# A change to a kernel

A Trainium2 kernel in raw Bass. Each change is traced through the code before it is run; then its result is given, and at the end why.

## The inputs

The reference program's inputs, by name, type and shape:

~~~text
L0_attn_x: float32 [16, 256, 128]
L0_attn_Wq: float32 [128, 128]
L0_attn_bq: float32 [128]
L0_attn_Wk: float32 [128, 32]
L0_attn_bk: float32 [32]
L0_attn_Wv: float32 [128, 32]
L0_attn_bv: float32 [32]
L0_attn_Wo: float32 [128, 128]
L0_attn_bo: float32 [128]
L0_ffn_gate_w: float32 [8, 128]
L0_ffn_experts_gate_up: float32 [8, 352, 128]
L0_ffn_experts_down: float32 [8, 128, 176]
L0_ffn_shared_gate_w: float32 [352, 128]
L0_ffn_shared_up_w: float32 [352, 128]
L0_ffn_shared_down_w: float32 [128, 352]
L0_ffn_shared_expert_gate_w: float32 [1, 128]
L1_attn_W_DQ: float32 [128, 32]
L1_attn_b_DQ: float32 [32]
L1_attn_W_UQ: float32 [32, 1024]
L1_attn_b_UQ: float32 [1024]
L1_attn_W_DKV: float32 [128, 32]
L1_attn_b_DKV: float32 [32]
L1_attn_W_UK: float32 [32, 1024]
L1_attn_b_UK: float32 [1024]
L1_attn_W_UV: float32 [32, 1024]
L1_attn_b_UV: float32 [1024]
L1_attn_W_QR: float32 [32, 256]
L1_attn_b_QR: float32 [256]
L1_attn_W_KR: float32 [128, 32]
L1_attn_b_KR: float32 [32]
L1_attn_W_O: float32 [1024, 128]
L1_attn_b_O: float32 [128]
L1_ffn_W1: float32 [128, 32]
L1_ffn_b1: float32 [32]
L1_ffn_W2: float32 [32, 8]
L1_ffn_b2: float32 [8]
L1_ffn_Wa: float32 [8, 128, 512]
L1_ffn_Wb: float32 [8, 512, 128]
~~~

## The kernel

This version passes the check below. Parts that the changes do not touch are left out, as marked.

~~~python
from collections import namedtuple
from contextlib import ExitStack
import numpy as np
import concourse.bass as bass
from concourse import mybir
F32 = mybir.dt.float32
F32R = mybir.dt.float32r
I32 = mybir.dt.int32
ALU = mybir.AluOpType
ACT = mybir.ActivationFunctionType
AX = mybir.AxisListType
P = 128
# ... lines 13 to 17 left out
NC = NT // TPC
# ... lines 19 to 35 left out
def wait(eng, sem, value, start=0):
# ... lines 37 to 51 left out
SMALL = dict(wqs=GQ0 * P, wks=P, wv=NKV0 * HD0, bqk=GQ0 + 1, bvb=NKV0 * HD0, wo=H, bo=H, masks=8, w1=RH1, b1=1, w2=E1, b2=E1,
             diag=NB, rev=E1, wdqs=P, wkap=DC1 + DR1, wckv=DC1, b1q=1, b1k=1, bckv=DC1, bo1=H, gw=GC, eps=1, ident=P, ones=P,
# ... lines 54 to 57 left out
def program(nc, a, out, stages):
    ctx = ExitStack()
    with ctx:
        def sb(name, shape, dt=F32):
            return ctx.enter_context(nc.sbuf_tensor(name, shape, dt))
        def sems(prefix, which):
            return names({n: ctx.enter_context(nc.semaphore(f"{prefix}_{n}")) for n in which.split()})
        PS = ctx.enter_context(nc.psum_tensor("PS", [P, 8, 512], F32))
        def bank(k, n=1):
            return PS[:, k:k + n, :].rearrange("p b n -> p (b n)")
# ... lines 68 to 75 left out
        RSTD, NBIAS = LN[:, 4, :], LN[:, 5, :]
        experts_at = nc.sbuf_base
        WG = [sb(f"WG{i}", [P, MT0 * P], F32R) for i in range(2)]
        WU = [sb(f"WU{i}", [P, MT0 * P], F32R) for i in range(2)]
        WD = [sb(f"WD{i}", [P, MT0, H], F32R) for i in range(2)]
        SEL = sb("SEL", [P, 2 * P], F32R)
        H3 = sb("H3", [P, MT0 * P - 2 * P], F32R)
        WTS = sb("WTS", [P, NT * P], F32R)
        ar_at = nc.sbuf_base
        AR = sb("AR", [P, 7936])
        XTR = nc.alloc_sbuf_tensor_at("XTR", [P, NT * P], F32R, offset=xt_at)
        XF = nc.alloc_sbuf_tensor_at("XF", [P, NT * P], F32, offset=xt_at + 4 * NT * P)
        BSA = nc.alloc_sbuf_tensor_at("BSA", [P, NH1 * P], F32R, offset=ar_at + 4 * 6144)
        ZW = nc.alloc_sbuf_tensor_at("ZW", [P, E1, 2, 2, FF1], F32R, offset=experts_at)
        SL = nc.alloc_sbuf_tensor_at("SL", [P, TOP1, 2, 2, FF1], F32R, offset=ar_at)
        RAWZ = nc.alloc_sbuf_tensor_at("RAWZ", [P, 6, 2, FF1], F32, offset=ar_at)
        assert 4 * E1 * 4 * FF1 <= ar_at - experts_at
        rr_at = nc.sbuf_base
        RR = sb("RR", [P, 2048], F32R)
        RRF = nc.alloc_sbuf_tensor_at("RRF", [P, 2048], F32, offset=rr_at)
        sm_base = nc.sbuf_base
        SM = sb("SM", [P, 4352])
        IDX = sb("IDX", [P, NB * TOP1], I32)
        sm_at = [0]
        def small(n):
            sm_at[0] += n
            assert sm_at[0] <= 4352
            return SM[:, sm_at[0] - n:sm_at[0]]
        G = sems("all", "x_in0 x_in1 x_in2 x_in3 small_in raw_in split stats_new zeroed table out_done")
        T = {}
        for name, n in SMALL.items():
            T[name] = small(n)
        T = names(T)
        va_at = sm_at[0]
        small(768)
        CBB = small(H)
        small(-sm_at[0] % 8)
        small(NH1 * P)
        BSB = nc.alloc_sbuf_tensor_at("BSB", [P, NH1 * P], F32R, offset=sm_base + 4 * (sm_at[0] - NH1 * P))
        WKAP2, B1K2, POWER = small(P), small(1), small(1)
        cg = small(2 * H)
# ... lines 117 to 122 stand in the diff
                "z_hi z_lo z_lo2 pooled r_pe r_act r_dve idx sel_u sel_d u_pe gelu h_hi h_lo z_pe sum back x_half x_new")
        BOTH = ("stats_done dve_chain m_chain r_chain rstd_in xn tr xt kv qh qs v s_pe smax mm mt qs2 st_pe "
                "exp av os ot ao aot_pe aot out x_new st_new zero xb")
        kinds = {"f0": FFN0, "f1": FFN1, "a0": BOTH + " k_chain kx q qx ks",
                 "a1": "m_chain r_chain kv qh qs v s_pe smax mm mt qs2 st_pe exp av os ot ao aot_pe aot out x_new zero xb kl kp_pe kp_hi "
                       "kp_lo raw_in blank prep_pe prep_hi prep_lo prep_copy"}
        N = sems("next", "chain ln var rstd xn tr xt")
        SEMS = {kind: sems(kind, which) for kind, which in kinds.items() if kind in stages}
        ST = [SEMS[kind] for kind in stages]
        tiles0, runs = MT0 * NC, {"f0": NC, "f1": NB, "a0": NB, "a1": NB}
        TOTAL = {
            "f0": dict({x: NC for x in "xna tr xt xhi xlo lg_pe lg_dve acc_copied back x_new st_new".split()},
                       **{x: tiles0 for x in "g_pe u_pe silu prod gated h_hi h_lo down".split()},
                       **{x: NC // 2 for x in "wt_pe wt_hi wt_lo".split()},
                       xn=0, w_pe=2 * NC, stats_done=1, rstd_in=1, nbias=1, p_max=1, p_exp=2, w_all=1),
            "f1": dict({x: NC for x in "xn xna tr pl xhi xlo".split()}, **{x: NB for x in "sum back x_half x_new".split()},
                       **{x: TOP1 * NB for x in "sel_u sel_d u_pe gelu z_pe".split()}, **{f"z_in{e}": 64 for e in range(4)},
                       h_hi=6 * NB, h_lo=6 * NB, z_hi=E1, z_lo=6, z_lo2=1, pooled=1, nbias=1,
                       stats_done=1, rstd_in=1, sub=1, r_pe=3, r_act=2, r_dve=1, idx=1),
            "a0": {}, "a1": {}}
        links = {}
        def counts(n):
            kind = stages[n]
            again = stages[:n].count(kind)
            assert not again or kind in ("f0", "f1")
            total = dict(TOTAL[kind])
            for x in kinds[kind].split():
                if x not in total and again:
                    total[x] = links.get((kind, x), 0)
            return names({x: again * total.get(x, 0) for x in kinds[kind].split()})
        def x_done(n):
            if n == 0:
                return G.stats_new, NC
            return ST[n - 1].st_new, counts(n - 1).st_new + runs[stages[n - 1]]
        def early(n):
            return n + 1 < len(stages) and stages[n + 1] in ("a1", "f1") and stages[n] in ("f1", "a1")
        def normed_before(n):
            return sum(runs[stages[j]] for j in range(n) if early(j))
        turned_before = normed_before
        MV = LN[:, 2:4, :].rearrange("p k t -> p (k t)").rearrange("p (t k) -> p t k", k=2)
        def next_stats(v, n, b, src):
# ... lines 164 to 174 left out
            g.wait_ge(N.ln, normed_before(n) + b + 1)
            g.tensor_scalar(LN[:, 5, ts], MV[:, ts, 1], EPS, None, ALU.add).then_inc(N.var, 1)
            g.wait_ge(N.var, normed_before(n) + b + 1)
            g.tensor_tensor(RSTD[:, ts], LN[:, 5, ts], POWER.to_broadcast([P, TPB]), ALU.pow).then_inc(N.rstd, 1)
        def next_normed(v, n, b, src):
            v.wait_ge(N.rstd, normed_before(n) + b + 1)
            wait(v, N.tr, b, turned_before(n))
            for t in range(TPB):
                k = slice(b * TPB + t, b * TPB + t + 1)
                last = v.tensor_scalar(XNB[:, t:t + 1, :], src[:, t:t + 1, :], MV[:, k, 0], RSTD[:, k], ALU.subtract, ALU.mult)
            last.then_inc(N.xn, 1)
        TAIL = {}
        def norm_dve(n):
            S, D = ST[n], counts(n)
            v = nc.vector
            sem, count = x_done(n)
            v.wait_ge(sem, count)
            ch = Chain(v, S.dve_chain, D.dve_chain)
            me, mo, ve, vo = STAT[:, :, 1], STAT[:, :, 4], STAT[:, :, 2], STAT[:, :, 5]
            ch.link(v.tensor_tensor(LN[:, 0, :], me, mo, ALU.add))
            ch.link(v.tensor_tensor(LN[:, 1, :], me, mo, ALU.subtract))
            ch.link(v.scalar_tensor_tensor(LN[:, 1, :], LN[:, 1, :], H / 4.0, LN[:, 1, :], ALU.mult, ALU.mult))
            ch.link(v.tensor_tensor(LN[:, 2, :], ve, vo, ALU.add))
            v.tensor_tensor(LN[:, 2, :], LN[:, 1, :], LN[:, 2, :], ALU.add).then_inc(S.stats_done, 1)
            v.wait_ge(S.rstd_in, D.rstd_in + 1)
            ch.link(v.reciprocal(RSTD, LN[:, 3, :]))
            ch.link(v.scalar_tensor_tensor(NBIAS, LN[:, 0, :], -0.5, RSTD, ALU.mult, ALU.mult))
            links[(stages[n], "dve_chain")] = ch.n
            def chunk_step(c, u):
                wait(v, S.tr, c - 1, D.tr)
                for t in range(TPC):
                    k = c * TPC + t
                    last = v.tensor_scalar(XN[:, u, t:t + 1, :], X[:, bass.ds(k, 1), :], RSTD[:, bass.ds(k, 1)],
                                           NBIAS[:, bass.ds(k, 1)], ALU.mult, ALU.add)
                last.then_inc(S.xn, 1)
            by_parity(v, chunk_step)
        def norm_pe(n):
            S, D = ST[n], counts(n)
            pe = nc.tensor
            def chunk_step(c, u):
                pe.wait_ge(S.xn, D.xn + c + 1)
                wait(pe, S.xt, c - 1, D.xt)
# ... lines 217 to 222 stand in the diff
            act = nc.scalar
            act.wait_ge(S.stats_done, D.stats_done + 1)
            act.activation(LN[:, 3, :], LN[:, 2, :], ACT.Sqrt, scale=1.0 / H, bias=T.eps).then_inc(S.rstd_in, 1)
            def chunk_step(c, u):
                act.wait_ge(S.tr, D.tr + c + 1)
                act.activation(XT[:, bass.ds(c * 512, 512)], bank(u), ACT.Copy).then_inc(S.xt, 1)
            by_parity(act, chunk_step)
        PREP_IN = stages.index("a1") - 1
        POOL = T.pool
        XTC = XT[:, 0:1024].rearrange("p (u n) -> p u n", u=2)
        LG = AR[:, 0:NT * GC].rearrange("p (t e) -> p t e", t=NT)
        ar = lambda o, n: AR[:, o:o + n]
        o = NT * GC
        PR = ar(o, NT * E0).rearrange("p (t e) -> p t e", t=NT)
        EQ = ar(o + 256, NT * E0).rearrange("p (t e) -> p t e", t=NT)
        OH = ar(o + 512, NT * E0).rearrange("p (t e) -> p t e", t=NT)
        P2 = ar(o + 768, NT * E0).rearrange("p (t e) -> p t e", t=NT)
        T1 = ar(o + 1024, NT)
        T2 = ar(o + 1056, NT)
        SG = ar(o + 1088, NT)
        WALL = ar(o + 1120, NT * NG0).rearrange("p (t e) -> p t e", t=NT)
        o2 = o + 1408
        SIL = ar(o2, 1024).rearrange("p (u n) -> p u n", u=2)
        PRD = ar(o2 + 1024, 1024).rearrange("p (u n) -> p u n", u=2)
        GAT = ar(o2 + 2048, 1024).rearrange("p (u n) -> p u n", u=2)
        ACC = ar(o2 + 3072, 512)
        HH = [RR[:, 0:512], RR[:, 512:1024], H3[:, 0:512]]
        HL = [RR[:, 1024:1536], RR[:, 1536:2048], H3[:, 512:1024]]
        def bc(x, n):
            return x.unsqueeze(2).to_broadcast([P, NT, n])
        SHARED = (E0 * I0) // P
        def w_count(c, m):
            return 2 * c + m // SHARED + 1
        def on_act(n):
            return TPC if n == 0 else TPC // 2
        def f0_norm_dve(n):
            S, D = ST[n], counts(n)
            v = nc.vector
            sem, count = x_done(n)
            v.wait_ge(sem, count)
            ch = Chain(v, S.dve_chain, D.dve_chain)
# ... lines 264 to 272 left out
            links[(stages[n], "dve_chain")] = ch.n
            v.wait_ge(S.nbias, D.nbias + 1)
            def normed(c):
                if on_act(n) == TPC:
                    return
                wait(v, S.tr, c - 1, D.tr)
                for t in range(on_act(n), TPC):
                    k = c * TPC + t
                    last = v.tensor_scalar(XN[:, c % 2, t, :], X[:, k, :], RSTD[:, k:k + 1], NBIAS[:, k:k + 1], ALU.mult, ALU.add)
                last.then_inc(S.xn, 1)
            def low(c):
                v.wait_ge(S.xhi, D.xhi + c + 1)
                v.tensor_tensor(XLO[:, c * 512:(c + 1) * 512], bank(c % 4), XHI[:, c * 512:(c + 1) * 512].bitcast(F32),
                                ALU.subtract).then_inc(S.xlo, 1)
            def logits(c):
                v.wait_ge(S.lg_pe, D.lg_pe + c + 1)
                v.tensor_copy(LG[:, c * TPC:(c + 1) * TPC, :],
                              bank(4 + c % 4)[:, 0:TPC * GC].rearrange("p (t e) -> p t e", t=TPC)).then_inc(S.lg_dve, 1)
            normed(0)
            normed(1)
            for c in range(NC):
                low(c)
                if c + 2 < NC:
                    normed(c + 2)
                if c > 0:
                    logits(c - 1)
            logits(NC - 1)
        def f0_norm_pe(n):
            S, D = ST[n], counts(n)
            pe = nc.tensor
            def turn(c):
                if on_act(n) < TPC:
                    pe.wait_ge(S.xn, D.xn + c + 1)
                pe.wait_ge(S.xna, D.xna + c + 1)
                wait(pe, S.xlo, c - 3, D.xlo)
                for t in range(TPC):
                    last = pe.transpose(bank(c % 4)[:, t * P:(t + 1) * P], XN[:, c % 2, t, :], ident)
                last.then_inc(S.tr, 1)
            def logits(c):
                pe.wait_ge(S.xt, D.xt + c + 1)
                wait(pe, S.lg_dve, c - 3, D.lg_dve)
                for t in range(TPC):
# ... lines 315 to 325 stand in the diff
            act.wait_ge(S.stats_done, D.stats_done + 1)
            act.activation(LN[:, 3, :], LN[:, 2, :], ACT.Sqrt, scale=1.0 / H, bias=T.eps).then_inc(S.rstd_in, 1)
            act.wait_ge(S.nbias, D.nbias + 1)
            def normed(c):
                wait(act, S.tr, c - 1, D.tr)
                for t in range(on_act(n)):
                    k = c * TPC + t
                    last = act.activation(XN[:, c % 2, t, :], X[:, k, :], ACT.Identity, scale=RSTD[:, k:k + 1],
                                          bias=NBIAS[:, k:k + 1])
                last.then_inc(S.xna, 1)
            normed(0)
            normed(1)
            for c in range(NC):
                act.wait_ge(S.tr, D.tr + c + 1)
                wait(act, S.lg_pe, c - 1, D.lg_pe)
                act.activation(XTC[:, c % 2, :], bank(c % 4), ACT.Copy).then_inc(S.xt, 1)
                act.activation(XHI[:, c * 512:(c + 1) * 512], bank(c % 4), ACT.Copy).then_inc(S.xhi, 1)
                if c + 2 < NC:
                    normed(c + 2)
        def f0_dve(n):
            S, D = ST[n], counts(n)
            v = nc.vector
            f0_norm_dve(n)
            ch = Chain(v, S.gate_chain, D.gate_chain)
            v.wait_ge(S.lg_dve, D.lg_dve + NC)
            LE = LG[:, :, 0:E0]
            ch.link(v.tensor_reduce(T1, LE, AX.X, ALU.max))
            v.tensor_tensor(PR, LE, bc(T1, E0), ALU.subtract).then_inc(S.p_max, 1)
            v.wait_ge(S.p_exp, D.p_exp + 2)
            ch.link(v.tensor_reduce(T1, PR, AX.X, ALU.add))
            ch.link(v.reciprocal(T2, T1))
            ch.link(v.tensor_tensor(PR, PR, bc(T2, E0), ALU.mult))
            src = PR
            for k in range(TOP0):
                ch.link(v.tensor_reduce(T1, src, AX.X, ALU.max))
                ch.link(v.tensor_tensor(EQ, src, bc(T1, E0), ALU.is_equal))
                ch.link(v.tensor_tensor(EQ, EQ, rev.unsqueeze(1).to_broadcast([P, NT, E0]), ALU.mult))
                ch.link(v.tensor_reduce(T2, EQ, AX.X, ALU.max))
                ch.link(v.tensor_tensor(EQ, EQ, bc(T2, E0), ALU.is_equal))
                if k == 0:
                    ch.link(v.tensor_copy(OH, EQ))
                    ch.link(v.scalar_tensor_tensor(P2.rearrange("p t e -> p (t e)"), EQ.rearrange("p t e -> p (t e)"), -2.0,
# ... lines 368 to 412 left out
                    g.tensor_tensor(HL[k % 3], GAT[:, m % 2, :], HH[k % 3].bitcast(F32),
                                    ALU.subtract).then_inc(S.h_lo, 1)
            for c in range(NC):
                chunk(c)
        def f0_act(n):
            S, D = ST[n], counts(n)
            act = nc.scalar
            f0_norm_act(n)
            act.wait_ge(S.p_max, D.p_max + 1)
            act.activation(PR, PR, ACT.Exp).then_inc(S.p_exp, 1)
            act.wait_ge(S.lg_dve, D.lg_dve + NC)
            act.activation(SG, LG[:, :, E0], ACT.Exp, scale=-1.0).then_inc(S.p_exp, 1)
            for r in range(NC // 2):
                act.wait_ge(S.wt_pe, D.wt_pe + r + 1)
                act.activation(WTS[0:NG0, r * 1024:(r + 1) * 1024], bank(2 * r, 2)[0:NG0, :], ACT.Copy).then_inc(S.wt_hi, 1)
            def high(c, m):
                k = MT0 * c + m
                act.wait_ge(S.gated, D.gated + k + 1)
                wait(act, S.down, k - 2, D.down)
                act.activation(HH[k % 3], GAT[:, m % 2, :], ACT.Copy).then_inc(S.h_hi, 1)
            def acc_copy(c):
                act.wait_ge(S.down, D.down + MT0 * c + MT0)
                wait(act, S.back, c, D.back)
                act.activation(ACC, bank(6), ACT.Copy, scale=0.5).then_inc(S.acc_copied, 1)
            def chunk(c, first):
                for m in range(MT0):
                    k = MT0 * c + m
                    if m == 3 and not first:
                        acc_copy(c - 1)
                    act.wait_ge(S.g_pe, D.g_pe + k + 1)
                    wait(act, S.prod, k - 1, D.prod)
                    act.activation(SIL[:, m % 2, :], bank(m % 2), ACT.Silu).then_inc(S.silu, 1)
                    if m > 0:
                        high(c, m - 1)
                    elif not first:
                        high(c - 1, MT0 - 1)
            for c in range(NC):
                chunk(c, c == 0)
            high(NC - 1, MT0 - 1)
            acc_copy(NC - 1)
        def f0_pe(n):
            S, D = ST[n], counts(n)
# ... lines 455 to 461 stand in the diff
                last.then_inc(S.wt_pe, 1)
            pe.wait_ge(G.split, 1)
            def product(out, w, m, c, sem):
                for j, (i, x) in enumerate(((0, XHI), (0, XLO), (1, XHI))):
                    last = pe.matmul(out, w[i][:, m * P:(m + 1) * P], x[:, bass.ds(c * 512, 512)],
                                     start=(j == 0), stop=(j == 2))
                last.then_inc(sem, 1)
            def up(c, m, first):
                k = MT0 * c + m
                if first and m == 0:
                    pe.wait_ge(S.wt_lo, D.wt_lo + 1)
                wait(pe, S.silu, k - 1, D.silu)
                product(bank(m % 2), WG, m, c, S.g_pe)
                if first and m == 0:
                    pe.wait_ge(S.wt_lo, D.wt_lo + 2)
                wait(pe, S.prod, k - 1, D.prod)
                product(bank(2 + m % 2), WU, m, c, S.u_pe)
                if m in (0, SHARED):
                    s = m // SHARED
                    if first and m == 0:
                        pe.wait_ge(S.wt_lo, D.wt_lo + NC // 2)
                    wait(pe, S.gated, MT0 * c if s else MT0 * (c - 1) + SHARED, D.gated)
                    pe.matmul(bank(4 + s), SEL[:, s * P:(s + 1) * P], WTS[:, bass.ds(c * 512, 512)],
                              start=True, stop=True).then_inc(S.w_pe, 1)
            def down(c, m):
                k = MT0 * c + m
                if m == 0:
                    wait(pe, S.acc_copied, c, D.acc_copied)
                pe.wait_ge(S.h_lo, D.h_lo + k + 1)
                for j, (i, h) in enumerate(((0, HH), (0, HL), (1, HH))):
                    last = pe.matmul(bank(6), WD[i][:, m, :], h[k % 3], start=(m == 0 and j == 0),
                                     stop=(m == MT0 - 1 and j == 2))
                last.then_inc(S.down, 1)
            def back(c):
                pe.wait_ge(S.acc_copied, D.acc_copied + c + 1)
                wait(pe, S.x_new, c, D.x_new)
                for t in range(TPC):
                    last = pe.transpose(bank(7)[:, t * P:(t + 1) * P], ACC[:, t * P:(t + 1) * P], ident)
                last.then_inc(S.back, 1)
            def chunk(c, first):
                for m in range(MT0):
                    up(c, m, first)
# ... lines 504 to 535 left out
        def a0_pool(n):
            S = ST[n]
            g = nc.gpsimd
            sem, count = x_done(n)
            g.wait_ge(sem, count)
# ... lines 541 to 546 left out
        def a0_pe(n):
# ... lines 548 to 567 left out
            def maxima(b):
                pe.wait_ge(S.mm, b + 1)
                wait(pe, S.qx, 2 * (b + 2) if b + 2 <= NB else 2 * NB)
                for k in range(2):
                    for j in range(4):
                        last = pe.transpose(bank(4, 2)[:, j * SEQ + k * P:j * SEQ + (k + 1) * P],
                                            MM0[:, (k * 4 + j) * P:(k * 4 + j + 1) * P], ident)
# ... lines 575 to 588 left out
                    pe.wait_ge(S.qs2, 2 * b + m + 1)
                wait(pe, S.exp, NS0 * b + m - 1)
                g, k, jp = m // 4, m // 2 % 2, m % 2
                pe.matmul(bank(2 + m % 2), KS0[b % 3][:, g, k * P:(k + 1) * P], QS0[b % 3][:, jp * 512:(jp + 1) * 512],
                          start=True, stop=True).then_inc(S.st_pe, 1)
            def values(b, g):
                pe.wait_ge(S.exp, NS0 * b + 4 * g + 4)
                if g == 0:
                    pe.wait_ge(S.v, b + 1)
                    wait(pe, S.ao, 2 * b - 1)
                if g == 2:
                    wait(pe, S.x_new, b)
                o = bank(6 + g // 2)
                for k in range(2):
                    for j in range(4):
                        last = pe.matmul(o[32 * j:32 * j + 32, g % 2 * SEQ:(g % 2 + 1) * SEQ], VA3[:, b % 3, k, g, :],
                                         PT[:, g % 2, k, j, :], start=(k == 0), stop=(k == 1), skip_group_check=True)
                last.then_inc(S.av, 1)
            def turn(b, half):
                pe.wait_ge(S.os, 2 * b + half + 1)
                for k in range(2):
                    for g in range(2):
                        at = half * 512 + g * SEQ + k * P
                        last = pe.transpose(bank(6 + half)[:, (k * 2 + g) * P:(k * 2 + g + 1) * P], OS[:, at:at + P], ident)
                last.then_inc(S.ot, 1)
            def back(b):
                pe.wait_ge(S.ao, 2 * b + 2)
                for k in range(2):
                    last = pe.transpose(bank(7)[:, k * P:(k + 1) * P], AO0[:, k * P:(k + 1) * P], ident)
                last.then_inc(S.aot_pe, 1)
            def project_out(b):
                pe.wait_ge(S.aot, b + 1)
                for k in range(2):
                    last = pe.matmul(bank(7)[:, SEQ + k * P:SEQ + (k + 1) * P], AOT0[:, k * P:(k + 1) * P], T.wo,
                                     start=True, stop=True)
                last.then_inc(S.out, 1)
            def step(i):
                now, next_, far, done = (0 <= i + d < NB for d in (0, 1, 2, -1))
                for m in range(NS0):
                    b, s = divmod(NS0 * (i + 1) + LEAD + m, NS0)
                    if 0 <= b < NB:
# ... lines 630 to 635 stand in the diff
                        values(i - 1, 3)
                    if m == 1 and far:
                        queries(i + 2, 0)
                    if m == 3 and far:
                        queries(i + 2, 1)
                    if m == 4 and done:
                        turn(i - 1, 1)
                    if m in (5, 9) and now:
                        values(i, m // 4 - 1)
                    if m == 7 and done:
                        back(i - 1)
                    if m == 10 and done:
                        project_out(i - 1)
                    if m == 12 and now:
                        turn(i, 0)
                    if m == 13 and next_:
                        maxima(i + 1)
                    if m == 13 and now:
                        values(i, 2)
            for i in range(-2, NB + 1):
                step(i)
        def a0_act(n):
            S = ST[n]
            act = nc.scalar
            norm_act(n)
            def keys(b, part):
                if part == 0:
                    act.wait_ge(S.kv, b + 1)
                    wait(act, S.ks, b)
                    act.activation(KX0, bank(4)[:, 0:SEQ], ACT.Identity, bias=T.bqk[:, 4:5])
                else:
                    act.activation(KH0, bank(4)[:, 0:SEQ], ACT.Identity, bias=T.bqk[:, 4:5]).then_inc(S.kx, 1)
            def query(b, j):
                half = j // 2
                if j % 2 == 0:
                    wait(act, S.qs, 2 * (b - 1) + half + 1)
                    act.wait_ge(S.q, 2 * b + half + 1)
                ins = act.activation(QX0[:, j * SEQ:(j + 1) * SEQ], bank(5 - half)[:, j % 2 * SEQ:(j % 2 + 1) * SEQ],
                                     ACT.Identity, bias=T.bqk[:, j:j + 1])
                if j % 2:
                    ins.then_inc(S.qx, 1)
# ... lines 677 to 844 left out
        def a1_pe(n):
# ... lines 846 to 873 left out
            def maxima(b):
                pe.wait_ge(S.mm, b + 1)
                wait(pe, S.kp_lo, NQ1 * (b + 1) + 3 if b + 1 < NB else NQ1 * NB)
                for k in range(2):
                    last = pe.transpose(bank(4)[:, k * P:(k + 1) * P], MM1[:, k, :], ident)
# ... lines 879 to 903 left out
                    wait(pe, N.xt, b - 1, turned_before(n))
                else:
                    wait(pe, S.x_new, b)
                o = bank(6 + g)
                for k in range(2):
                    for j in range(4):
                        pe.matmul(o[32 * j:32 * j + 32, 0:SEQ], VA1[:, b % 4, k, :], PT[:, g, k, j, :],
                                  start=(k == 0), stop=(k == 1), skip_group_check=True)
                for k in range(2):
                    for j in range(4):
                        last = pe.matmul(o[32 * j:32 * j + 32, SEQ:2 * SEQ], ones[:, 0:32], PT[:, g, k, j, :],
                                         start=(k == 0), stop=(k == 1), skip_group_check=True)
                last.then_inc(S.av, 1)
            def turn(b, g):
                pe.wait_ge(S.os, 2 * b + g + 1)
                for q in range(4):
                    last = pe.transpose(bank(6 + g)[:, q * P:(q + 1) * P], OS[:, g * 512 + q * P:g * 512 + (q + 1) * P], ident)
                last.then_inc(S.ot, 1)
            def back(b):
                pe.wait_ge(S.ao, 2 * b + 2)
                for q in range(4):
                    last = pe.transpose(bank(7)[:, q * P:(q + 1) * P], AO1[:, q * P:(q + 1) * P], ident)
                last.then_inc(S.aot_pe, 1)
            def project_out(b):
                pe.wait_ge(S.aot, b + 1)
                for k in range(2):
                    for g in range(2):
                        last = pe.matmul(bank(7)[:, k * P:(k + 1) * P], AOT1[:, g * SEQ + k * P:g * SEQ + (k + 1) * P],
                                         cg[:, g * H:(g + 1) * H], start=(g == 0), stop=(g == 1))
                last.then_inc(S.out, 1)
            def next_turn(b):
                pe.wait_ge(N.xn, normed_before(n) + b + 1)
                if b + 1 < NB:
                    pe.wait_ge(S.ao, 2 * (b + 1) + 1)
                for t in range(TPB):
                    last = pe.transpose(bank(6)[:, t * P:(t + 1) * P], XNB[:, t, :], ident)
                last.then_inc(N.tr, 1)
            def step(i):
                now, next_, far, done, gone = (0 <= i + d < NB for d in (0, 1, 2, -1, -2))
                for m in range(NS1):
                    b, s = divmod(NS1 * (i + 1) + LEAD1 + m, NS1)
                    if 0 <= b < NB:
# ... lines 946 to 951 stand in the diff
                    if m == 4 and far:
                        head_keys(i + 2, 2)
                        head_keys(i + 2, 3)
                    if i == NB - 1:
                        early_route_pe(n + 1, m)
                    if m == 0 and far:
                        project(i + 2)
                    if m == 1 and done:
                        values(i - 1, 1)
                    if m == 3 and gone:
                        next_turn(i - 2)
                    if m == 3 and done:
                        turn(i - 1, 1)
                    if m == 5 and now:
                        values(i, 0)
                    if m == 5 and done:
                        back(i - 1)
                    if m == 6 and next_:
                        maxima(i + 1)
                    if m == 7 and now:
                        turn(i, 0)
                    if m == 7 and done:
                        project_out(i - 1)
            for i in range(-2, NB):
                step(i)
            TAIL["pe"] = names(dict(values=values, turn=turn, back=back, project_out=project_out, next_turn=next_turn))
        def a1_act(n):
            S = ST[n]
            act = nc.scalar
            def inputs(b):
                act.wait_ge(S.kv, b + 1)
                wait(act, S.kp_pe, NQ1 * b)
                act.activation(KXH1, bank(5)[:, 0:SEQ], ACT.Identity, bias=B1K2)
                wait(act, S.qs, b)
                act.activation(QX1, bank(5)[:, SEQ:2 * SEQ], ACT.Identity, bias=T.b1q)
            def rounded(b):
                act.activation(QH1, bank(5)[:, SEQ:2 * SEQ], ACT.Identity, bias=T.b1q).then_inc(S.qh, 1)
            def head_keys(b, q):
                act.wait_ge(S.kp_pe, NQ1 * b + q + 1)
                wait(act, S.kp_lo, NQ1 * b + q - 1)
                act.activation(KH1[:, q % 2 * 512:(q % 2 + 1) * 512], bank(4 + q % 2), ACT.Copy).then_inc(S.kp_hi, 1)
            def exps(b, m):
# ... lines 994 to 1200 left out
        def prep_pool_early(n):
            S = ST[n]
            g = nc.gpsimd
            sem, count = x_done(n - 1)
            g.wait_ge(sem, count)
# ... lines 1206 to 1227 left out
        DD = ar(7232, 2 * NB * TOP1).rearrange("p (a b k) -> p a b k", a=2, b=NB)
        W48 = ar(7328, NB * TOP1)
        R5, N5 = LN[:, 0, :], LN[:, 1, :]
        HB = [RR[:, 0:1024], RR[:, 1024:2048], XTR[:, 0:1024]]
        LB = [XTR[:, 1024 * (u + 1):1024 * (u + 2)] for u in range(3)]
        NZ = NB * TOP1
        POOL_LO = 6
        def zone_sems(n):
            S = ST[n]
            return S.z_in0, S.z_in1, S.z_in2, S.z_in3
        def f1_sp(n):
            S, D = ST[n], counts(n)
            sp = nc.sync
            sem, count = x_done(n)
            sp.wait_ge(sem, count)
            for e in range(E1):
                z_in, before = zone_sems(n)[e % 4], D.z_in0 + e // 4 * 32
                if e >= 4:
                    sp.wait_ge(z_in, before)
                if e >= 6:
                    sp.wait_ge(S.z_lo, D.z_lo + e - 5)
                sp.dma_start(RAWZ[:, e % 6, 0, :], a.zone_up[e]).then_inc(z_in, 16)
                sp.dma_start(RAWZ[:, e % 6, 1, :], a.zone_down[e]).then_inc(z_in, 16)
                if e == 5 and n == PREP_IN:
                    prep_sp(n + 1)
        def halves(n):
            return (XLO, XHI) if n and early(n - 1) else (XHI, XLO)
        def early_high(n, c):
            S, D, A = ST[n], counts(n), ST[n - 1]
            act = nc.scalar
            act.wait_ge(A.st_pe, NS1 * (NB - 2 if c < 4 else NB))
            act.wait_ge(N.xt, turned_before(n - 1) + 2 * c + 2)
            at = slice(c * 512, (c + 1) * 512)
            act.activation(XLO[:, at], XF[:, at], ACT.Copy).then_inc(S.xhi, 1)
        def early_low(n):
            S, D = ST[n], counts(n)
            g = nc.gpsimd
            for c in range(4):
                g.wait_ge(S.xhi, D.xhi + c + 1)
                at = slice(c * 512, (c + 1) * 512)
                g.tensor_tensor(XHI[:, at], XF[:, at], XLO[:, at].bitcast(F32), ALU.subtract).then_inc(S.xlo, 1)
# ... lines 1269 to 1274 stand in the diff
                wait(pe, S.xlo, c - 1, D.xlo)
                for t in range(TPC):
                    last = pe.transpose(bank(c % 2)[:, t * P:(t + 1) * P], XN[:, c % 2, t, :], ident)
                last.then_inc(S.tr, 1)
                for t in range(TPC):
                    b = 2 * c + t // TPB
# ... lines 1281 to 1286 stand in the diff
            act.wait_ge(S.stats_done, D.stats_done + 1)
            act.activation(LN[:, 3, :], LN[:, 2, :], ACT.Sqrt, scale=1.0 / H, bias=T.eps).then_inc(S.rstd_in, 1)
            act.wait_ge(S.nbias, D.nbias + 1)
            z_in = zone_sems(n)
            def normed(c):
                wait(act, S.pl, c - 1, D.pl)
                for t in range(TPC // 2):
                    k = c * TPC + t
                    last = act.activation(XN[:, c % 2, t, :], X[:, k, :], ACT.Identity, scale=RSTD[:, k:k + 1],
                                          bias=NBIAS[:, k:k + 1])
                last.then_inc(S.xna, 1)
            normed(0)
            normed(1)
            for c in range(NC):
                act.wait_ge(S.tr, D.tr + c + 1)
                act.activation(XHI[:, c * 512:(c + 1) * 512], bank(c % 2), ACT.Copy).then_inc(S.xhi, 1)
                if c + 2 < NC:
                    normed(c + 2)
                act.wait_ge(z_in[c % 4], D.z_in0 + c // 4 * 32 + 32)
                act.activation(ZW[:, c, :, 0, :], RAWZ[:, c % 6, :, :], ACT.Copy).then_inc(S.z_hi, 1)
        def f1_norm_dve(n):
            S, D = ST[n], counts(n)
            v = nc.vector
            sem, count = x_done(n)
            v.wait_ge(sem, count)
            ch = Chain(v, S.dve_chain, D.dve_chain)
            me, mo, ve, vo = STAT[:, :, 1], STAT[:, :, 4], STAT[:, :, 2], STAT[:, :, 5]
            ch.link(v.tensor_tensor(LN[:, 0, :], me, mo, ALU.add))
            ch.link(v.tensor_tensor(LN[:, 1, :], me, mo, ALU.subtract))
            ch.link(v.scalar_tensor_tensor(LN[:, 1, :], LN[:, 1, :], H / 4.0, LN[:, 1, :], ALU.mult, ALU.mult))
            ch.link(v.tensor_tensor(LN[:, 2, :], ve, vo, ALU.add))
            v.tensor_tensor(LN[:, 2, :], LN[:, 1, :], LN[:, 2, :], ALU.add).then_inc(S.stats_done, 1)
            v.wait_ge(S.rstd_in, D.rstd_in + 1)
            ch.link(v.reciprocal(RSTD, LN[:, 3, :]))
            v.scalar_tensor_tensor(NBIAS, LN[:, 0, :], -0.5, RSTD, ALU.mult, ALU.mult).then_inc(S.nbias, 1)
            links[(stages[n], "dve_chain")] = ch.n
            v.wait_ge(S.nbias, D.nbias + 1)
            def normed(c):
                wait(v, S.pl, c - 1, D.pl)
                for t in range(TPC // 2, TPC):
                    k = c * TPC + t
                    last = v.tensor_scalar(XN[:, c % 2, t, :], X[:, k, :], RSTD[:, k:k + 1], NBIAS[:, k:k + 1], ALU.mult, ALU.add)
# ... lines 1329 to 1331 left out
            for c in range(NC):
                v.wait_ge(S.xhi, D.xhi + c + 1)
                v.tensor_tensor(XLO[:, c * 512:(c + 1) * 512], bank(c % 2), XHI[:, c * 512:(c + 1) * 512].bitcast(F32),
                                ALU.subtract).then_inc(S.xlo, 1)
# ... lines 1336 to 1428 left out
        def f1_pe(n):
# ... lines 1430 to 1446 left out
            def up(z):
# ... lines 1448 to 1452 left out
                if z % (2 * TOP1) == 0:
                    pe.wait_ge(S.xlo, D.xlo + z // (2 * TOP1) + 1)
# ... lines 1455 to 1474 left out
            def back(b):
# ... lines 1476 to 1485 left out
                    pe.wait_ge(S.idx, D.idx + 2)
                for t in range(TPB):
                    last = pe.transpose(bank(6 + b % 2)[:, t * P:(t + 1) * P], SUMT[:, b % 2, t * P:(t + 1) * P], ident)
                last.then_inc(S.back, 1)
            def next_turn(b):
                pe.wait_ge(N.xn, normed_before(n) + b + 1)
                for t in range(TPB):
                    last = pe.transpose(bank(6 + b % 2)[:, SEQ + t * P:SEQ + (t + 1) * P], XNB[:, t, :], ident)
                last.then_inc(N.tr, 1)
            if resident:
                A = TAIL["pe"]
                A.values(NB - 1, 1)
                up(0)
                A.turn(NB - 1, 1)
                up(1)
                A.back(NB - 1)
                A.project_out(NB - 1)
            for z in range(2 if resident else 0, NZ):
                up(z)
                if z >= 2:
                    down(z - 2)
                if z % TOP1 == 2 and z > TOP1:
                    back(z // TOP1 - 1)
                if early(n) and z % TOP1 == 0 and z >= 3 * TOP1:
                    next_turn(z // TOP1 - 3)
                if resident and z in (2, 4):
                    A.next_turn(NB - 3 + z // 2)
                if resident and z == 6:
                    pe.wait_ge(N.xt, turned_before(n))
                    pe.wait_ge(S.x_new, D.x_new + 1)
                    route_tokens(pe, n, 1, bank(6), NB)
                if resident and z == 7:
                    route_hidden(pe, n, 1, bank(6), NB)
                if resident and z == 16:
                    pe.wait_ge(S.x_new, D.x_new + 4)
                    route_spread(pe, n, 1, bank(7), NB)
            down(NZ - 2)
            if early(n):
                next_turn(NB - 3)
            down(NZ - 1)
            if early(n):
# ... lines 1527 to 1532 stand in the diff
            act = nc.scalar
            resident = n and early(n - 1)
            if not resident:
                f1_norm_act(n)
                route_tanh(act, n, 0, bank(2), NB)
                route_exp(act, n, 0, NB)
                if n == PREP_IN:
                    prep_act(n + 1)
            def gelu(z):
                act.wait_ge(S.u_pe, D.u_pe + z + 1)
                act.activation(bank(z % 2 * 2, 2), bank(z % 2 * 2, 2), ACT.Gelu_apprx_tanh).then_inc(S.gelu, 1)
            def high(z, h):
                if h == 0:
                    act.wait_ge(S.gelu, D.gelu + z + 1)
                    wait(act, S.z_pe, z - 2, D.z_pe)
                    if z == 0:
                        act.wait_ge(S.idx, D.idx + 1)
                    if resident and z == FIRST * TOP1:
                        act.wait_ge(S.idx, D.idx + 2)
                act.activation(HB[z % 3][:, h * 512:(h + 1) * 512], bank(z % 2 * 2 + h), ACT.Copy,
                               scale=W48[:, z:z + 1]).then_inc(S.h_hi, 1)
            def sums(b):
                act.wait_ge(S.z_pe, D.z_pe + TOP1 * (b + 1))
                wait(act, S.back, b - 1, D.back)
                act.activation(SUMT[:, b % 2, :], bank(4 + b % 2)[:, 0:SEQ], ACT.Copy).then_inc(S.sum, 1)
            if resident:
                A = TAIL["act"]
                A.out_sums(NB - 1, 1)
            for z in range(NZ):
                gelu(z)
                high(z, 0)
                high(z, 1)
                if z % TOP1 == 1 and z > TOP1:
                    sums(z // TOP1 - 1)
                if resident and z == 0:
                    A.turned(NB - 1)
                if resident and z in (2, 4):
                    A.next_copy(NB - 3 + z // 2)
                if resident and z == 6:
                    route_tanh(act, n, 1, bank(6), NB)
                if resident and z == 8:
                    route_exp(act, n, 1, NB)
# ... lines 1575 to 1577 left out
        def f1_dve(n):
# ... lines 1579 to 1631 left out
            def late_low(c):
                v.wait_ge(S.xhi, D.xhi + c + 1)
                at = slice(c * 512, (c + 1) * 512)
                v.tensor_tensor(XHI[:, at], XF[:, at], XLO[:, at].bitcast(F32), ALU.subtract).then_inc(S.xlo, 1)
# ... lines 1636 to 1731 left out
        def _(sp):
# ... lines 1733 to 1757 left out
        def _(g):
# ... lines 1759 to 1790 left out
        def _(act):
# ... lines 1792 to 1798 left out
        def _(pe):
# ... lines 1800 to 1803 left out
        def _(v):
# ... lines 1805 to 1815 left out
def layout(inputs):
# ... lines 1817 to 1875 left out
    s["ident"][:] = np.eye(P)
# ... lines 1877 to 1916 left out
~~~

## The check

Each version is built for the chip and then run in the instruction-level simulator with its race detector on. The run must end, and the outputs must be finite and agree with the reference within bounds. A version can fail by a data race, a semaphore race, a deadlock, NaN or inf, wrong values, a read of memory that it has not written, or a refusal by the build. The simulator fills memory that was never written with NaN and refuses most reads of bytes that still belong to an earlier tile. The race detector takes semaphore waits and drains, with what follows from them, as order. Queue order serves between TensorE's matmuls and transposes, except in the row-tile case below; on another engine it does not order a compute instruction's write after an earlier compute instruction's read, whatever the distance. It also counts as data races, when nothing orders them, two engines on one PSUM bank and 32-partition quadrant, reads included; two matmuls from different row tiles of one tiling mode into one bank and quadrant; and two Pool instructions in which different Q7 cores both read or both write the same 16 partitions, the cores being counted from each operand's start partition. A wait on an engine's compute instruction covers its earlier compute instructions. Most reads of SBUF or PSUM bytes last written under another tensor's name are refused, padding included.

## Change 1, to the kernel above

~~~diff
--- before.py
+++ after.py
@@ -117,6 +117,9 @@
         cb = small(H)
         rev, ident, ones = T.rev, T.ident, T.ones
         block = ctx.enter_context(nc.Block())
+        def keep_busy(pe, o, count):
+            for _ in range(count):
+                pe.matmul(o[:, 0:P], ident, ident, start=True, stop=True)
         FFN0 = ("stats_done dve_chain gate_chain rstd_in nbias xn xna tr xt xhi xlo lg_pe lg_dve p_max p_exp w_all wt_pe wt_hi wt_lo "
                 "g_pe u_pe w_pe silu prod gated h_hi h_lo down acc_copied back x_new st_new")
         FFN1 = ("stats_done dve_chain rt_chain sub rstd_in nbias xn xna tr pl xhi xlo z_in0 z_in1 z_in2 z_in3 "
@@ -217,6 +220,8 @@
                 for t in range(TPC):
                     last = pe.transpose(bank(u)[:, t * P:(t + 1) * P], XN[:, u, t, :], ident)
                 last.then_inc(S.tr, 1)
+                keep_busy(pe, bank(4), 3)
+            keep_busy(pe, bank(4), 12)
             by_parity(pe, chunk_step)
         def norm_act(n):
             S, D = ST[n], counts(n)
@@ -315,11 +320,14 @@
                     last = pe.matmul(bank(4 + c % 4)[:, t * GC:(t + 1) * GC], XTC[:, c % 2, t * P:(t + 1) * P], T.gw,
                                      start=True, stop=True)
                 last.then_inc(S.lg_pe, 1)
+            keep_busy(pe, bank(3), 8 if n else 20)
             for c in range(NC):
                 turn(c)
                 if c > 0:
                     logits(c - 1)
             logits(NC - 1)
+            pe.wait_ge(S.xlo, D.xlo + NC)
+            keep_busy(pe, bank(0), 38 if n else 46)
         def f0_norm_act(n):
             S, D = ST[n], counts(n)
             act = nc.scalar
@@ -455,7 +463,6 @@
             pe = nc.tensor
             f0_norm_pe(n)
             pe.wait_ge(S.w_all, D.w_all + 1)
-            pe.wait_ge(S.xlo, D.xlo + NC)
             for r in range(NC // 2):
                 for t in range(2 * TPC):
                     last = pe.transpose(bank(2 * r, 2)[0:NG0, t * P:(t + 1) * P], WALL[:, r * 2 * TPC + t, :], ident)
@@ -630,6 +637,8 @@
                         scores(b, s)
                     if now:
                         scores_t(i, m)
+                    if i < 0:
+                        keep_busy(pe, bank(2), 1)
                     if m == 0 and far:
                         key_value(i + 2)
                     if m == 1 and done:
@@ -946,6 +955,8 @@
                         scores(b, s)
                     if now:
                         scores_t(i, m)
+                    if i < 0:
+                        keep_busy(pe, bank(2), -i)
                     if m == 2 and far:
                         head_keys(i + 2, 0)
                         head_keys(i + 2, 1)
@@ -1269,6 +1280,7 @@
         def f1_norm_pe(n):
             S, D = ST[n], counts(n)
             pe = nc.tensor
+            keep_busy(pe, bank(4), 12)
             for c in range(NC):
                 pe.wait_ge(S.xn, D.xn + c + 1)
                 pe.wait_ge(S.xna, D.xna + c + 1)
@@ -1281,6 +1293,7 @@
                     last = pe.matmul(bank(3)[:, b:b + 1], XN[:, c % 2, t, :], ones[:, 0:1], start=(t % TPB == 0),
                                      stop=(t % TPB == TPB - 1))
                 last.then_inc(S.pl, 1)
+                keep_busy(pe, bank(4), 3)
         def f1_norm_act(n):
             S, D = ST[n], counts(n)
             act = nc.scalar
@@ -1527,6 +1540,7 @@
                 next_turn(NB - 2)
             back(NB - 1)
             if early(n):
+                keep_busy(pe, bank(0), 12)
                 next_turn(NB - 1)
         def f1_act(n):
             S, D = ST[n], counts(n)
~~~

### Trace

1. Hunks in order.
 - (117) `keep_busy(pe, o, count)` issues fp32 matmuls with `ident` as both operands into `o[:, 0:P]`, `start=True, stop=True`, with no increment.
 - (217) `norm_pe`: 3 matmuls into bank 4 after each chunk's `S.tr`, and 12 before the loop.
 - (315) `f0_norm_pe`: 20 or 8 into bank 3 before the first `turn`. After the last `logits`, the `S.xlo` wait and then 46 or 38 into bank 0.
 - (455) `f0_pe`: the `S.xlo` wait is removed.
 - (630) `a0_pe.step`: one into bank 2 per m while i < 0.
 - (946) `a1_pe.step`: `-i` into bank 2 per m while i < 0.
 - (1269, 1281) `f1_norm_pe`: 12 into bank 4 first, and 3 after each `S.pl`.
 - (1527) `f1_pe` tail: 12 into bank 0 before the last `next_turn`, if `early(n)`.

2. Legality. `ident` is `T.ident`, 128 fp32 columns of `SM` on 128 partitions. The output is 128 fp32 columns, 512 bytes inside one 2 KiB bank, written by TensorE. Stationary width is 128 and moving width 128. `ident` is bound before the helper and in the same scope. K is 128, so no partial row tile arises from these matmuls. The product is the identity, hence finite. Nothing here is refused.

3. Is an open accumulation group damaged by `start=True`? The Trainium skill's PSUM page says it clears the bits of the whole bank over the quadrants written. In `f1_norm_pe` the open groups are in `bank(3)[:, b:b+1]`, while the filler goes to bank 4. Each pair of columns also ends before the filler. In `f0_norm_pe` the logits groups are single matmuls in banks 4 to 7, with fillers in 3 and 0. In the attention steps the filler is in bank 2, and the printed groups there (a0 `scores_t`) are single matmuls. `values` groups use banks 6 and 7 and are completed inside the call. No partial sum is lost.

4. First trips of `f0_norm_pe`, n = 0. The 20 matmuls come before `pe.wait_ge(S.xna, ...)`. Formerly the first use of `ident` followed S.xna, and ACT reaches S.xna only after the Sqrt that reads `T.eps`, another slice of `SM`. That gave an indirect order after the small-input DMA. Now `ident` is read with no printed wait in front of it. Who orders it? Either the PE block body (1800-1803, left out) waits on `G.small_in`, or nothing does. The gap has room for a wait, a loop header and a call beside the next decorator. The deciding line is left out, so this remains the main open exposure. If there were no wait, it would be a race between the DMA write and the PE read.

5. Bank 3 at that point. For n = 0 no earlier stage used it. `turn(3)` writes it later on PE, in queue order, and ACT and DVE read it after `S.tr` = 4, which covers earlier PE instructions. For n > 0 the previous stage's readers matter. After a0, bank 3 holds `scores_t` of odd m, read by the exponentials. `values(NB-1, 3)` waits `S.exp, NS0*b + 16`, every one of them. After f0, bank 3 is an up product read by DVE. `down` waits `h_lo`, which follows `h_hi`, which waits `S.gated`. Readers are finished.

6. End of `f0_norm_pe`. Readers of bank 0 are ACT (`xt`, `xhi`) and DVE `low`, for c = 0 and 4 with NC = 8. `low(c)` waits `S.xhi` c + 1 and increments `S.xlo`. PE waits `S.xlo` at D.xlo + 8 before the filler, so both readers are behind it. Can that wait hang? DVE order is low(7), logits(6), logits(7). low(7) needs xhi 8, for which ACT needs tr 8 and lg_pe 7. PE has issued all turns and logits already. logits(7) on PE needs lg_dve 4 (c - 3), from DVE logits(3), which precedes low(7). No cycle.

7. The removed wait. `f0_pe` calls `f0_norm_pe` immediately before it, and the same wait with the same value is now inside. The transposes into banks 0 to 7 still follow it. Between the filler and those transposes only PE touches bank 0: the gate work on DVE and ACT is in `AR`. The move loses nothing.

8. `norm_pe` fillers, bank 4, entering from f0. Bank 4 held the token weights (`pe.matmul(bank(4 + s), SEL...)`), consumed in the gating. The last `down` waited for the final `h_lo`, hence for the final `gated`. ACT in `norm_act` reads only bank(u), 0 or 1. The three matmuls after each `S.tr` are not covered by that increment, but ACT's read is in another bank. Later readers of bank 4 (`keys`) wait on `S.kv`, issued after all fillers. Closed for chunks 0, 1, a middle one and 7 alike, as the bank does not vary.

9. `a0_pe`, i = -2 and -1. `scores_t` writes `bank(2 + m % 2)` only when `now`, i >= 0. Among the other printed users are `maxima` in 4 and 5, queries in 5 and 4, and values in 6 and 7. `scores(b, s)` does run at i = -1, possibly at the end of i = -2, and its bank is left out. In steady state bank 2 is occupied by `scores_t` at every even m, with an exp wait of one step behind, so a scores block there would need its own handshake. That leaves banks 0 and 1 for it. The first exponentials read bank 2 after `st_pe` from i = 0, m = 0, which follows all 32 fillers in PE order. Old readers from f0 (DVE's `prod` on bank 2) are before the last `gated`.

10. `a1_pe`, i = -2 (2 per m) and -1 (1 per m). The prior stage is f1, whose z = NZ - 1 is odd (NZ = 3·NB with NB = 16 by two tiles each) and occupies banks 2 and 3. ACT `high` and the low step read it, and `down(NZ-1)` consumes the low halves. Its own waits are left out, but its operands cannot be valid before them. a1's `inputs` and `head_keys` read banks 5 and 4, `maxima` writes 4. The a1 scores banks are left out. The resident f1 starting `up(0)` in banks 0 and 1 before the last `turn` fits scores in 0 and 1 and the transposed scores in 2 and 3.

11. `f1_norm_pe`, bank 4, entered after f0; the resident case skips the norm. The last writer in f0 is the token-weight matmul of step 8. Its reading must precede the final `gated`, and the last `down` waited for the final `h_lo`, which follows it. Earlier readers of bank 4 precede that write. During the norm, ACT and DVE read banks 0, 1 and the pooled bank 3. The route then takes bank 2. During the norm no other engine is on bank 4.

12. f1 tail, bank 0. Last contents are z = NZ - 2, even, banks 0 and 1. `down(NZ-2)` took its `HB` and `LB`, so GELU, `high` and the low subtraction are over. ACT's `sums` are in banks 4 and 5, and DVE's copies of the next turn are from 6 and 7. `next_turn(NB-1)` still waits `N.xn`. The filler raises no semaphore and alters no count.

13. Weighing. All fillers land in banks whose printed readers are closed by waits already on PE, and every later use overwrites with `start=True` or a transpose. The riskiest new access is the read of `ident` at the start of stage 0, closed only if the left-out PE block head waits for the small inputs. Next are the score banks of a0 and a1 during i < 0. Neither shows a fault in the printed lines, so the forecast is a pass, with a data race as the alternative.

Verdict before the run: it passes the check (chance of passing: 77 in 100).

### Result

The version passed the check. It also gave the right result on a Trainium2 chip.

## Why change 1 passed

A near version failed with a data race:

~~~text
PsumBankConflict: PSUM bank conflict (core 0): PE WRITE(PS) and the earlier DVE READ(PS) both use PSUM bank 4, partitions 0-31, and nothing orders them: the earlier instruction is DVE instruction #50 and engine PE is only synchronized with DVE instructions through #48.
Prior Instruction I-18573 : DVE TensorCopy wait:S[f0_lg_pe]>=5 out=[dt.float32@AR_set+160:[[7936, 128], [1, 40]]] in=[dt.float32@PS_set+2048:[[4096, 128], [1, 40]]]  update:S[f0_lg_dve]++1
[cut]
~~~

From that version to this one:

~~~diff
--- before.py
+++ after.py
@@ -327,5 +327,6 @@
                     logits(c - 1)
             logits(NC - 1)
-            keep_busy(pe, bank(4), 38 if n else 46)
+            pe.wait_ge(S.xlo, D.xlo + NC)
+            keep_busy(pe, bank(0), 38 if n else 46)
         def f0_norm_act(n):
             S, D = ST[n], counts(n)
@@ -463,5 +464,4 @@
             f0_norm_pe(n)
             pe.wait_ge(S.w_all, D.w_all + 1)
-            pe.wait_ge(S.xlo, D.xlo + NC)
             for r in range(NC // 2):
                 for t in range(2 * TPC):
~~~

The riskiest place is the filler after `logits(NC - 1)` in `f0_norm_pe`. At that point DVE may still be copying logits out of banks 4 to 7.

The near version wrote bank 4 there. The last PE wait on that copying is in `logits(7)`: `wait(pe, S.lg_dve, c - 3, D.lg_dve)`, count 4, which covers DVE `logits(3)`. The blamed read waits `f0_lg_pe` >= 5, so it is `logits(4)`, reading bank 4. From `low(4), logits(3), low(5), logits(4)`, #48 is likely `logits(3)` and #50 is `logits(4)`, as the message says.

The passing version writes bank 0 after `pe.wait_ge(S.xlo, D.xlo + NC)`. That count comes from `low(7)`. It covers `low(4)`, the last DVE reader of bank 0, and through `S.xhi` both ACT reads of it. Queue order also puts `logits(4)` before `low(7)`. By the printed order, the new bank alone (`low(4)` precedes `logits(3)`) or the earlier wait alone would have removed this conflict; neither was tried alone (not run).

The deciding rule, two engines on one PSUM bank and quadrant need an order, is in the message. The Trainium skill's PSUM page calls such an overlap a hardware error on trn2.

The trace in hindsight. The forecast was right. Step 6 decided it: it put both kinds of bank 0 reader behind `S.xlo` = 8. Step 6 is false in one number, "ACT needs tr 8 and lg_pe 7": `wait(act, S.lg_pe, c - 1, D.lg_pe)` at c = 7 asks for 6. The absence of a cycle stands.

Step 13 ranked the read of `ident` first and did not name the unfinished bank 4 to 7 copies, where the near version failed. Steps 4, 9, 10, 11 and 12 rested partly on left-out lines, and step 9 inferred the a0 score banks. The pass settles for the simulator that `ident` is ordered in stage 0 and that those banks do not clash; the unseen lines that do it remain unprinted.

To carry over. When TensorE filler matmuls are added after a pipelined loop, find the last reader of the chosen PSUM bank on each other engine and compare it with the highest count TensorE has waited for; a lagged wait such as `c - 3` leaves the last trips' readers uncovered.
